# A change to a kernel

A Trainium2 kernel in raw Bass. Each change is traced through the code before it is run; then its result is given, and at the end why.

## The inputs

From the reference program:

~~~python
kernel_name = 'mk_gnn_resnorm_d2_gnn_r8_7e9587'
~~~

The reference program's inputs, by name, type and shape:

~~~text
x: float32 [12500, 96]
src: int32 [212500]
dst: int32 [212500]
edge_attr_96: float32 [212500, 96]
L0_gnn_W: float32 [96, 96]
L0_gnn_b: float32 [96]
L1_gnn_Wq: float32 [96, 96]
L1_gnn_bq: float32 [96]
L1_gnn_Wk: float32 [96, 96]
L1_gnn_bk: float32 [96]
L1_gnn_We: float32 [96, 96]
L1_gnn_be: float32 [96]
L1_gnn_Wv: float32 [96, 96]
L1_gnn_bv: float32 [96]
~~~

## The kernel

This version passes the check below. Parts that the changes do not touch are left out, as marked.

~~~python
from contextlib import ExitStack
import concourse.bass as bass
from concourse import mybir
from concourse.alu_op_type import AluOpType as ALU
FP32 = mybir.dt.float32
I32 = mybir.dt.int32
ACT = mybir.ActivationFunctionType
AX = mybir.AxisListType
DVE_ENGINE = mybir.EngineType.DVE
PE_ENGINE = mybir.EngineType.PE
POOL_ENGINE = mybir.EngineType.Pool
ACT_ENGINE = mybir.EngineType.Activation
SP_ENGINE = mybir.EngineType.SP
P = 128
NODES, EDGES, D, HEADS = 12500, 212500, 96, 8
HD = D // HEADS
NT = -(-NODES // P)
ET = -(-EDGES // P)
G = 4
NG = -(-ET // G)
TAIL_ROWS = -(-(EDGES - (ET - 1) * P) // 32) * 32
WIN = 64
CT = 4
CN = CT * P
NC = -(-NT // CT)
PER = -(-(CN * EDGES) // (NODES * G * P))
LAG = 4
RINGC = 4
RN = RINGC * CN
SW = RN + WIN
SLOTS = RINGC * CT
W0 = 2 * D
R0 = 8
R1 = 6
RO = 4
RE = 4
QA = 3
XP = 7
XN = NT // XP
W1 = D + HEADS
TINY = 1e-37
LIMIT = 64.0
EPS_MSG, EPS_LN, EPS_Z, CLIP = 1e-7, 1e-5, 1e-6, 5.0
def tiles_of_group(g):
    return min(G, ET - g * G)
def tiles_of_chunk(c):
    return min(CT, NT - c * CT)
def last_group(c):
    return min(PER * (c + 1) + LAG, NG - 1)
def build(nc, x, src_pt, dst_pt, first, ids, edge_t, w0, wqkv, we, out):
    ctx = ExitStack()
    with ctx:
        def sb(name, shape, dt=FP32):
            return ctx.enter_context(nc.sbuf_tensor(name, shape, dt))
        def ps(name, shape, dt=FP32):
            return ctx.enter_context(nc.psum_tensor(name, shape, dt))
        def sem(name):
            return ctx.enter_context(nc.semaphore(name))
        query = nc.dram_tensor("query", (NT * P + P, D), FP32, kind="Internal").ap()
        key_value = nc.dram_tensor("key_value", (NT * P, 2 * D), FP32, kind="Internal").ap()
        state0 = nc.dram_tensor("state0", (NT * P, 3 * D), FP32, kind="Internal").ap()
        state1 = nc.dram_tensor("state1", (NT * P, W1), FP32, kind="Internal").ap()
        projection = nc.dram_tensor("projection", (P, D), FP32, kind="Internal").ap()
        x1 = sb("x1", [P, NT, D])
        sums0 = sb("sums0", [P, SLOTS * W0])
        sums1 = sb("sums1", [W1, SW])
        rows = sb("rows", [P, R1, G, 2 * D])
        src_i = sb("src_i", [P, NG * G], I32)
        rel = sb("rel", [P, NG, G])
        lane = sb("lane", [P, NG, G])
        base = sb("base", [P, NG], I32)
        slot = sb("slot", [1, NG], I32)
        halves = sb("halves", [1, NG, 2], I32)
        done_to = sb("done_to", [P, (NG // PER + 2) * PER], I32)
        ahead = sb("ahead", [P, NG])
        relu = sb("relu", [P, 2, G, D])
        ex = sb("ex", [P, 2, G, 2 * D])
        onehot = sb("onehot", [P, RO, G, P])
        onehot_t = sb("onehot_t", [P, 2, 2, P])
        ea = sb("ea", [D + 1, RE, G, P])
        qw = sb("qw", [P, RE, 2 * D])
        prod = sb("prod", [P, 2, G, D])
        score = sb("score", [P, 2, G, HEADS])
        vals = sb("vals", [P, 2, G, W1])
        merged = sb("merged", [P, CT, D])
        mt = sb("mt", [D + 1, CN])
        x1t = sb("x1t", [D + 1, CN])
        qkv = sb("qkv", [P, 2, CT, 3 * D])
        ys = sb("ys", [P, CT, D])
        outs = sb("outs", [P, 2, CT, D])
        bn = sb("bn", [P, CT, 6])
        mv = sb("mv", [P, CT, 2])
        inv = sb("inv", [P, CT])
        std = sb("std", [P, CT])
        zr = sb("zr", [P, CT, HEADS])
        iota_i = sb("iota_i", [P, P], I32)
        iota_w = sb("iota_w", [P, P])
        ident = sb("ident", [P, P])
        zeros = sb("zeros", [P, 3 * D])
        ones = sb("ones", [1, P])
        w0_sb = sb("w0_sb", [D + 1, D])
        wqkv_sb = sb("wqkv_sb", [D + 1, 3 * D])
        we_sb = sb("we_sb", [D + 1, D])
        xmax = sb("xmax", [P, XP])
        both = sb("both", [P, 2])
        lim = sb("lim", [P, 4])
        top1 = sb("top1", [1, 4])
        gneg = sb("gneg", [P, 1])
        flag = sb("flag", [1, 1], I32)
        xr = rows[:, :, :, :].rearrange("p a b c -> p (a b c)")[:, 0:R0 * G * D].rearrange(
            "p (a b c) -> p a b c", b=G, c=D)
        dst_i = qkv[:, :, :, :].rearrange("p a b c -> p (a b c)")[:, 0:NG * G].bitcast(I32)
        line = qkv[0:1, :, :, :].rearrange("p a b c -> p (a b c)")
        e_ids = line[:, 0:2 * P].bitcast(I32)
        e_state, e_row, e_diff, e_query, e_proj, e_prod = (
            line[:, lo * D:hi * D] for lo, hi in ((3, 6), (6, 8), (8, 10), (10, 11), (11, 12), (12, 13)))
        onehot1 = onehot[:, :, :, :].rearrange("p a b c -> p (a b c)")[:, 0:RO * G * WIN].rearrange(
            "p (a b c) -> p a b c", b=G, c=WIN)
        banks = ps("banks", [P, 8, 512])
        ps_sum0 = [banks[:, b, 0:W0] for b in range(2)]
        ps_mt = banks[0:D, 6, :]
        ps_y = banks[:, 2, 0:CT * D].rearrange("p (a b) -> p a b", b=D)
        ps_xt = banks[0:D, 3, :]
        ps_qkv = [banks[:, 4 + b, 0:3 * D] for b in range(2)]
        ps_misc = banks[:, 7, :]
        ps_e = [banks[:, b, 0:G * D] for b in range(2)]
        ps_q = [banks[:, 2 + b, 0:G * D] for b in range(2)]
        ps_t = banks[:, 4, 0:2 * P]
        ps_sum1 = [banks[0:W1, 5 + b, 0:WIN] for b in range(2)]
        ps_z = banks[:, 7, 0:CT * W1].rearrange("p (a b) -> p a b", b=W1)
        s_src = [sem(f"s_src{b}") for b in range(2)]
        s_dst = sem("s_dst")
        s_x = [sem(f"s_x{b}") for b in range(XP)]
        s_w = sem("s_w")
        s_const = sem("s_const")
        s_init = sem("s_init")
        s_dve = sem("s_dve")
        s_both = sem("s_both")
        s_flat = sem("s_flat")
        s_top = sem("s_top")
        s_spread = sem("s_spread")
        s_gneg = sem("s_gneg")
        s_flag = sem("s_flag")
        s_wi = sem("s_wi")
        s_row = [sem(f"s_row{r}") for r in range(R0)]
        s_relu = sem("s_relu")
        s_exp = sem("s_exp")
        s_p = sem("s_p")
        s_oh = sem("s_oh")
        s_sum = sem("s_sum")
        s_add = sem("s_add")
        s_zero = sem("s_zero")
        s_back0 = sem("s_back0")
        s_ma = sem("s_ma")
        s_msg = sem("s_msg")
        s_mtr = sem("s_mtr")
        s_mt = sem("s_mt")
        s_yx = sem("s_yx")
        s_y = sem("s_y")
        s_bn = sem("s_bn")
        s_ag = sem("s_ag")
        s_ve = sem("s_ve")
        s_var = sem("s_var")
        s_std = sem("s_std")
        s_norm = sem("s_norm")
        s_xtr = sem("s_xtr")
        s_x1t = sem("s_x1t")
        s_qkv = sem("s_qkv")
        s_ev = sem("s_ev")
        s_kvw = [sem(f"s_kvw{b}") for b in range(2)]
        s_pad = sem("s_pad")
        s_row1 = [sem(f"s_row1_{r}") for r in range(R1)]
        s_ea = [sem(f"s_ea{r}") for r in range(RE)]
        s_qw = [sem(f"s_qw{r}") for r in range(RE)]
        s_oh1 = sem("s_oh1")
        s_tr1 = sem("s_tr1")
        s_oht = sem("s_oht")
        s_ee = sem("s_ee")
        s_qe = sem("s_qe")
        s_pk = sem("s_pk")
        s_pe = sem("s_pe")
        s_red = sem("s_red")
        s_clip = sem("s_clip")
        s_exp1 = sem("s_exp1")
        s_vals = sem("s_vals")
        s_sum1 = sem("s_sum1")
        s_add1 = sem("s_add1")
        s_zero1 = sem("s_zero1")
        s_back1 = sem("s_back1")
        s_fold1 = sem("s_fold1")
        s_z = sem("s_z")
        s_zr = sem("s_zr")
        s_quot = sem("s_quot")
        s_res = sem("s_res")
        s_bn1 = sem("s_bn1")
        s_ag1 = sem("s_ag1")
        s_ve1 = sem("s_ve1")
        s_var1 = sem("s_var1")
        s_std1 = sem("s_std1")
        s_y2 = sem("s_y2")
        s_out = [sem(f"s_out{b}") for b in range(2)]
        s_prep = sem("s_prep")
        s_eids = sem("s_eids")
        s_load = sem("s_load")
        s_one = sem("s_one")
        s_diff = sem("s_diff")
        s_eexp = sem("s_eexp")
# ... lines 208 to 221 left out
        def irregular(engine, kind):
            engine.wait_ge(s_flag, 1)
            return nc.values_load_multi_w_load_instructions(
                flag[0:1, 0:1], engines=[kind], min_val=0, max_val=1,
                skip_runtime_bounds_check_because="it is 0 or 1")[1][0]
        def group_values(kind, table, g, top):
            n = min(4, NG - g)
            return nc.values_load_multi_w_load_instructions(
                table[0:1, g:g + n], engines=[kind], min_val=0, max_val=top,
                skip_runtime_bounds_check_because=why)[1]
        def ring(c):
            return (c % RINGC) * CN
        def slots(c, n):
            lo = (c % RINGC) * CT * W0
            return sums0[:, lo:lo + n * W0].rearrange("p (k c) -> p k c", c=W0)
# ... lines 237 to 239 left out
            def store_tables(c):
                b, n = c % 2, tiles_of_chunk(c)
                sp.wait_ge(s_ev, c * CT + n)
                lo, hi = c * CN, c * CN + n * P
                sp.dma_start(query[lo:hi, :].rearrange("(k p) c -> p k c", p=P),
                             qkv[:, b, 0:n, 0:D]).then_inc(s_kvw[b], 16)
                sp.dma_start(key_value[lo:hi, :].rearrange("(k p) c -> p k c", p=P),
                             qkv[:, b, 0:n, D:3 * D]).then_inc(s_kvw[b], 16)
            def store_out(c):
                b, n = c % 2, tiles_of_chunk(c)
                sp.wait_ge(s_y2, c + 1)
                sp.dma_start(out[:, c * CT:c * CT + n, :], outs[:, b, 0:n, :]).then_inc(s_out[b], 16)
            def tables_written():
                for b in range(2):
                    sp.wait_ge(s_kvw[b], 32 * ((NC + 1 - b) // 2))
# ... lines 255 to 288 left out
                def load_edges(g):
                    r, n = g % RE, tiles_of_group(g)
                    if g >= RE:
                        sp.wait_ge(s_ee, g - RE + 1)
                    sp.dma_start(ea[0:D, r, 0:n, :], edge_t[g].rearrange("c (k e) -> c k e", e=P)[:, 0:n, :]
                                 ).then_inc(s_ea[r], 16)
                def load_queries(g, node):
                    r = g % RE
                    if g >= RE:
                        sp.wait_ge(s_qe, g - RE + 1)
                    for half in range(2):
                        sp.dma_start(qw[half * WIN:(half + 1) * WIN, r, half * D:(half + 1) * D],
                                     query[bass.ds(node, WIN), :]).then_inc(s_qw[r], 16)
# ... lines 302 to 321 left out
                sp.nop(nofuse=True)
            with sp.If(irregular(sp, SP_ENGINE)):
                flat0 = state0.rearrange("(k p) c -> p k c", p=P)
                flat1 = state1.rearrange("(k p) c -> p k c", p=P)
                sp.dma_start(flat0, zeros[:, :].unsqueeze(1).to_broadcast([P, NT, 3 * D])).then_inc(s_prep, 16)
                sp.dma_start(flat1, zeros[:, 0:W1].unsqueeze(1).to_broadcast([P, NT, W1])).then_inc(s_prep, 16)
                sp.wait_ge(s_prep, 32)
                edge_by_edge([(e_row[:, 0:D], x, "src"), (e_state, state0, "dst")], s_eids, s_load, s_new,
                             s_store, state0, e_state)
                for c in range(NC):
                    lo, n = c * CN, tiles_of_chunk(c)
                    if c >= RINGC:
                        sp.wait_ge(s_zero, c - RINGC + 2)
                    sp.dma_start(slots(c, n), state0[lo:lo + n * P, D:3 * D].rearrange("(k p) c -> p k c", p=P)
                                 ).then_inc(s_back0, 16)
                    store_tables(c)
                tables_written()
                def project(g, k):
                    sp.dma_start(ea[0:D, 0, 0, :], edge_t[bass.ds(g, 1)].rearrange("a c n -> (a c) n")
                                 [:, k * P:(k + 1) * P]).then_inc(s_tin1, 16)
                    sp.wait_ge(s_pcp, g * G + (k + 1))
                    sp.nop(nofuse=True)
                    sp.dma_start(projection, prod[:, 0, 0, :]).then_inc(s_pst, 16)
                    sp.wait_ge(s_pst, g * (16 * G) + 16 * (k + 1))
                    sp.nop(nofuse=True)
                edge_by_edge([(e_row, key_value, "src"), (e_query, query, "dst"), (e_state[:, 0:W1], state1, "dst"),
                              (e_proj, projection, "edge")], s_eids1, s_load1, s_new1, s_store1, state1,
                             e_state[:, 0:W1], project)
                for c in range(NC):
                    lo, n = c * CN, tiles_of_chunk(c) * P
                    if c >= RINGC:
                        sp.wait_ge(s_zero1, c - RINGC + 2)
                    with nc.allow_non_contiguous_dma(reason="the ordered path turns its rows over"):
                        sp.dma_start(sums1[:, ring(c):ring(c) + n],
                                     state1[lo:lo + n, :].rearrange("n c -> c n")).then_inc(s_back1, 16)
                    store_out(c)
                sp.nop(nofuse=True)
            for b in range(2):
                sp.wait_ge(s_out[b], 16 * ((NC + 1 - b) // 2))
        @block.gpsimd
        def _(pool):
            pool.iota(iota_i[:, :], pattern=[[1, P]], base=0, channel_multiplier=0).then_inc(s_const, 1)
            pool.memset(ident[:, :], 1.0).then_inc(s_const, 1)
            pool.wait_ge(s_const, 2)
            pool.affine_select(out=ident[:, :], in_=ident[:, :], compare_op=ALU.is_equal, fill=0.0,
                               base=0, pattern=[[-1, P]], channel_multiplier=1).then_inc(s_const, 1)
            pool.iota(done_to[:, :], pattern=[[CN, NG // PER + 2], [0, PER]], base=-CN,
                      channel_multiplier=0).then_inc(s_const, 1)
            def gather(g, r, to, table, s):
                for u in range(tiles_of_group(g)):
                    n = TAIL_ROWS if g * G + u == ET - 1 else P
                    pool.indirect_dma_start(
                        out=to[0:n, r, u, :], out_offset=None, in_=table,
                        in_offset=bass.IndirectOffsetOnAxis(ap=src_i[0:n, g * G + u:g * G + u + 1], axis=0)
                    ).then_inc(s, 16)
            pool.wait_ge(s_src[0], 16)
            for g in range(R0):
                gather(g, g, xr, x, s_row[g])
            pool.wait_ge(s_src[1], 16)
            with pool.If(1 - irregular(pool, POOL_ENGINE)):
                for g in range(R0, NG):
                    pool.wait_ge(s_relu, g - R0 + 1)
                    gather(g, g % R0, xr, x, s_row[g % R0])
                for b in range(2):
                    pool.wait_ge(s_kvw[b], 32 * ((NC + 1 - b) // 2))
                for g in range(NG):
                    if g >= R1:
                        pool.wait_ge(s_vals, g - R1 + 1)
                    gather(g, g % R1, rows, key_value, s_row1[g % R1])
                pool.nop(nofuse=True)
        @block.tensor
        def _(pe):
            pe.wait_ge(s_const, 4)
            pe.wait_ge(s_both, 2)
            for j in range(2):
                last = nc.tensor.transpose(ps_misc[0:1, j * P:(j + 1) * P], both[:, j:j + 1], ident[:, :])
            last.then_inc(s_flat, 1)
            pe.wait_ge(s_top, 1)
            pe.wait_ge(s_init, 1)
            nc.tensor.matmul(ps_misc[:, 2 * P:2 * P + 1], ones[:, :], top1[:, 2:3], start=True,
                             stop=True).then_inc(s_spread, 1)
            pe.wait_ge(s_wi, 1)
            pe.wait_ge(s_w, 48)
            def turn_merged(c):
                pe.wait_ge(s_msg, c + 1)
                if c:
                    pe.wait_ge(s_mt, c)
                for u in range(tiles_of_chunk(c)):
                    last = nc.tensor.transpose(ps_mt[:, u * P:(u + 1) * P], merged[:, u, :], ident[:, :])
                last.then_inc(s_mtr, 1)
            def nodes_out(c):
                pe.wait_ge(s_mt, c + 1)
                if c:
                    pe.wait_ge(s_yx, c)
                for u in range(tiles_of_chunk(c)):
                    last = nc.tensor.matmul(ps_y[:, u, :], mt[:, u * P:(u + 1) * P], w0_sb[:, :], start=True, stop=True)
                last.then_inc(s_y, 1)
            def turn_nodes(c):
                pe.wait_ge(s_norm, c + 1)
                if c:
                    pe.wait_ge(s_x1t, c)
                for u in range(tiles_of_chunk(c)):
                    last = nc.tensor.transpose(ps_xt[:, u * P:(u + 1) * P], x1[:, c * CT + u, :], ident[:, :])
                last.then_inc(s_xtr, 1)
            def project_nodes(c):
                pe.wait_ge(s_x1t, c + 1)
                for u in range(tiles_of_chunk(c)):
                    k = c * CT + u
                    if k >= 2:
                        pe.wait_ge(s_ev, k - 1)
                    nc.tensor.matmul(ps_qkv[k % 2], x1t[:, u * P:(u + 1) * P], wqkv_sb[:, :],
                                     start=True, stop=True).then_inc(s_qkv, 1)
            def turn_sums(c, n_added):
                pe.wait_ge(s_add1, n_added)
                if c and c % RINGC == 0:
                    pe.wait_ge(s_fold1, c // RINGC)
                if c:
                    pe.wait_ge(s_quot, c)
                for u in range(tiles_of_chunk(c)):
                    lo = ring(c) + u * P
                    last = nc.tensor.transpose(ps_z[:, u, :], sums1[:, lo:lo + P], ident[0:W1, 0:W1])
                last.then_inc(s_z, 1)
            with pe.If(1 - irregular(pe, PE_ENGINE)):
                def sum_rows(g):
                    b, r, n = g % 2, g % RO, tiles_of_group(g)
                    pe.wait_ge(s_oh, g + 1)
                    pe.wait_ge(s_p, g + 1)
                    if g >= 2:
                        pe.wait_ge(s_add, g - 1)
                    for u in range(n):
                        last = nc.tensor.matmul(ps_sum0[b], onehot[:, r, u, :], ex[:, b, u, :],
                                                start=u == 0, stop=u == n - 1)
                    last.then_inc(s_sum, 1)
                def node_stages(at):
                    for c in range(NC):
                        if last_group(c) + 1 == at:
                            turn_merged(c)
                        if last_group(c) + 3 == at:
                            nodes_out(c)
                        if last_group(c) + 7 == at:
                            turn_nodes(c)
                        if last_group(c) + 8 == at:
                            project_nodes(c)
                for g in range(NG):
                    sum_rows(g)
                    node_stages(g - 1)
                for at in range(NG - 1, NG + 9):
                    node_stages(at)
                pe.wait_ge(s_add, NG)
                pe.wait_ge(s_norm, NC)
                pe.wait_ge(s_x1t, NC)
                pe.wait_ge(s_ev, NT)
                def edge_products(g):
                    b, r = g % 2, g % RE
                    pe.wait_ge(s_ea[r], 16 * (g // RE + 1))
                    if g >= 2:
                        pe.wait_ge(s_pe, g - 1)
                    for u in range(tiles_of_group(g)):
                        last = nc.tensor.matmul(ps_e[b][:, u * D:(u + 1) * D], ea[:, r, u, :], we_sb[:, :],
                                                start=True, stop=True)
                    last.then_inc(s_ee, 1)
                def query_rows(g):
                    b, r = g % 2, g % RE
                    pe.wait_ge(s_oht, g + 1)
                    pe.wait_ge(s_qw[r], 32 * (g // RE + 1))
                    if g >= 2:
                        pe.wait_ge(s_pk, g - 1)
                    for j in range(2):
                        last = nc.tensor.matmul(ps_q[b][:, 2 * j * D:2 * (j + 1) * D], onehot_t[:, b, j, :],
                                                qw[:, r, :], start=True, stop=True)
                    last.then_inc(s_qe, 1)
                def turn_onehot(g):
                    pe.wait_ge(s_oh1, g + 1)
                    if g:
                        pe.wait_ge(s_oht, g)
                    for j in range(2):
                        last = nc.tensor.transpose(
                            ps_t[:, j * P:(j + 1) * P],
                            onehot1[:, g % RO, 2 * j:2 * j + 2, :].rearrange("p a b -> p (a b)"), ident[:, :])
                    last.then_inc(s_tr1, 1)
                def sum_values(g):
                    b, n = g % 2, tiles_of_group(g)
                    pe.wait_ge(s_vals, g + 1)
                    if g >= 2:
                        pe.wait_ge(s_add1, g - 1)
                    for u in range(n):
                        last = nc.tensor.matmul(ps_sum1[b], vals[:, b, u, :], onehot1[:, g % RO, u, :],
                                                start=u == 0, stop=u == n - 1)
                    last.then_inc(s_sum1, 1)
                turn_onehot(0)
                edge_products(0)
                query_rows(0)
                turn_onehot(1)
                for g in range(NG + 1):
                    if g + 1 < NG:
                        edge_products(g + 1)
                        query_rows(g + 1)
                    if g + 2 < NG:
                        turn_onehot(g + 2)
                    if g:
                        sum_values(g - 1)
                    for c in range(NC):
                        if last_group(c) + 3 == g:
                            turn_sums(c, last_group(c) + 1)
                for c in range(NC):
                    if last_group(c) + 3 > NG:
                        turn_sums(c, last_group(c) + 1)
                pe.nop(nofuse=True)
            with pe.If(irregular(pe, PE_ENGINE)):
                for c in range(NC):
                    turn_merged(c)
                    nodes_out(c)
                    turn_nodes(c)
                    project_nodes(c)
                with pe.Fori(0, NG * G) as t:
                    pe.wait_ge(s_tin1, t * 16 + 16)
                    nc.tensor.matmul(ps_e[0][:, 0:D], ea[:, 0, 0, :], we_sb[:, :], start=True,
                                     stop=True).then_inc(s_proj, 1)
                for c in range(NC):
                    pe.wait_ge(s_back1, 16 * (c + 1))
                    turn_sums(c, 0)
                pe.nop(nofuse=True)
        @block.scalar
        def _(act):
            def copy_merged(c):
                n = tiles_of_chunk(c) * P
                act.wait_ge(s_mtr, c + 1)
                if c:
                    act.wait_ge(s_y, c)
                nc.scalar.copy(mt[0:D, 0:n], ps_mt[:, 0:n]).then_inc(s_mt, 1)
            def root(c):
                n = tiles_of_chunk(c)
                act.wait_ge(s_var, c + 1)
                if c:
                    act.wait_ge(s_norm, c)
                nc.scalar.activation(std[:, 0:n], inv[:, 0:n], ACT.Sqrt).then_inc(s_std, 1)
            def copy_turned(c):
                n = tiles_of_chunk(c) * P
                act.wait_ge(s_xtr, c + 1)
                if c:
                    act.wait_ge(s_qkv, c * CT)
                nc.scalar.copy(x1t[0:D, 0:n], ps_xt[:, 0:n]).then_inc(s_x1t, 1)
            def copy_projected(c):
                if c >= 2:
                    act.wait_ge(s_kvw[c % 2], 32 * (c // 2))
                for u in range(tiles_of_chunk(c)):
                    k = c * CT + u
                    act.wait_ge(s_qkv, k + 1)
                    nc.scalar.copy(qkv[:, c % 2, u, :], ps_qkv[k % 2]).then_inc(s_ev, 1)
            def root1(c):
                n = tiles_of_chunk(c)
                act.wait_ge(s_var1, c + 1)
                nc.scalar.activation(std[:, 0:n], inv[:, 0:n], ACT.Sqrt).then_inc(s_std1, 1)
            with act.If(1 - irregular(act, ACT_ENGINE)):
                def relu_rows(g):
                    b, r, n = g % 2, g % R0, tiles_of_group(g)
                    act.wait_ge(s_row[r], 16 * G * (g // R0) + 16 * n)
                    if g >= 2:
                        act.wait_ge(s_p, g - 1)
                    nc.scalar.activation(relu[:, b, 0:n, :], xr[:, r, 0:n, :], ACT.Relu).then_inc(s_relu, 1)
                def exp_rows(g):
                    b, n = g % 2, tiles_of_group(g)
                    act.wait_ge(s_relu, g + 1)
                    if g >= 2:
                        act.wait_ge(s_sum, g - 1)
                    nc.scalar.activation(ex[:, b, 0:n, 0:D], relu[:, b, 0:n, :], ACT.Exp,
                                         bias=gneg[:, :]).then_inc(s_exp, 1)
                def node_stages(at):
                    for c in range(NC):
                        if last_group(c) + 2 == at:
                            copy_merged(c)
                        if last_group(c) + 4 == at:
                            root(c)
                        if last_group(c) + 7 == at:
                            copy_turned(c)
                        if last_group(c) + 8 == at:
                            copy_projected(c)
                act.wait_ge(s_gneg, 1)
                relu_rows(0)
                for g in range(NG):
                    if g + 1 < NG:
                        relu_rows(g + 1)
                    exp_rows(g)
                    node_stages(g - 2)
                for at in range(NG - 2, NG + 9):
                    node_stages(at)
                def copy_onehot(g):
                    act.wait_ge(s_tr1, g + 1)
                    if g >= 2:
                        act.wait_ge(s_qe, g - 1)
                    nc.scalar.copy(onehot_t[:, g % 2, :, :].rearrange("p a b -> p (a b)"), ps_t).then_inc(s_oht, 1)
                def exp_scores(g):
                    b, n = g % 2, tiles_of_group(g)
                    act.wait_ge(s_clip, g + 1)
                    if g >= 2:
                        act.wait_ge(s_sum1, g - 1)
                    nc.scalar.activation(vals[:, b, 0:n, D:W1], score[:, b, 0:n, :], ACT.Exp).then_inc(s_exp1, 1)
                copy_onehot(0)
                copy_onehot(1)
                for g in range(NG):
                    if g + 2 < NG:
                        copy_onehot(g + 2)
                    exp_scores(g)
                    for c in range(NC):
                        if last_group(c) + 6 == g:
                            root1(c)
                for c in range(NC):
                    if last_group(c) + 6 >= NG:
                        root1(c)
                act.nop(nofuse=True)
            with act.If(irregular(act, ACT_ENGINE)):
                with act.Fori(0, NG * G * P) as n:
                    act.wait_ge(s_diff, n + 1)
                    nc.scalar.activation(e_diff, e_diff, ACT.Exp).then_inc(s_eexp, 1)
                for c in range(NC):
                    copy_merged(c)
                    root(c)
                    copy_turned(c)
                    copy_projected(c)
                with act.Fori(0, NG * G) as t:
                    act.wait_ge(s_proj, t + 1)
                    nc.scalar.copy(prod[:, 0, 0, :], ps_e[0][:, 0:D]).then_inc(s_pcp, 1)
                    with act.Fori(0, P) as u:
                        act.wait_ge(s_clip1, t * P + u + 1)
                        nc.scalar.activation(e_prod[:, 0:HEADS], e_prod[:, 0:HEADS], ACT.Exp).then_inc(s_eexp1, 1)
                for c in range(NC):
                    root1(c)
                act.nop(nofuse=True)
        @block.vector
        def _(dve):
            chain = [0]
            def link(ins):
                chain[0] += 1
                ins.then_inc(s_dve, 1)
                dve.wait_ge(s_dve, chain[0])
            V = nc.vector
            V.memset(zeros[:, :], 0.0)
            V.memset(ones[:, :], 1.0)
            V.memset(ea[D:D + 1, :, :, :], 1.0)
            V.memset(mt[D:D + 1, :], 1.0)
            V.memset(x1t[D:D + 1, :], 1.0)
            V.memset(qw[:, :, :], 0.0)
            V.memset(both[:, :], 0.0)
            V.memset(onehot[:, :, :, :], 0.0).then_inc(s_init, 1)
            V.memset(sums0[:, :], 0.0).then_inc(s_zero, 1)
            V.memset(sums1[:, :], 0.0).then_inc(s_zero1, 1)
            dve.wait_ge(s_const, 4)
            V.tensor_copy(iota_w[:, :], iota_i[:, :])
            dve.wait_ge(s_dst, 32)
            first_node = base[:, :].unsqueeze(2).to_broadcast([P, NG, G])
            V.tensor_scalar(slot[:, :], base[0:1, :], RN - 1, None, ALU.bitwise_and)
            half = V.tensor_scalar(halves[:, :, 0], base[0:1, :], WIN, None, ALU.add)
# ... lines 674 to 695 left out
            def make_onehot0(g):
                n = tiles_of_group(g)
                V.tensor_tensor(onehot[:, g % RO, 0:n, :], iota_w[:, :].unsqueeze(1).to_broadcast([P, n, P]),
                                lane[:, g, 0:n].unsqueeze(2).to_broadcast([P, n, P]), ALU.is_equal).then_inc(s_oh, 1)
            def make_onehot1(g):
                n = tiles_of_group(g)
                V.tensor_tensor(onehot1[:, g % RO, 0:n, :], iota_w[:, 0:WIN].unsqueeze(1).to_broadcast([P, n, WIN]),
                                rel[:, g, 0:n].unsqueeze(2).to_broadcast([P, n, WIN]), ALU.is_equal).then_inc(s_oh1, 1)
# ... lines 704 to 709 left out
            V.tensor_scalar(wqkv_sb[:, 0:D], wqkv_sb[:, 0:D], float(HD) ** -0.5, None, ALU.mult).then_inc(s_wi, 1)
            dve.wait_ge(s_flat, 1)
            link(V.tensor_reduce(top1[:, 0:2], ps_misc[0:1, 0:2 * P].rearrange("p (a b) -> p a b", b=P), AX.X, ALU.max))
            V.tensor_scalar(top1[:, 2:3], top1[:, 0:1], 0.0, -1.0, ALU.max, ALU.mult).then_inc(s_top, 1)
            link(V.tensor_scalar(top1[:, 3:4], top1[:, 0:1], LIMIT, None, ALU.is_gt))
            V.tensor_tensor(flag[:, :], top1[:, 3:4], top1[:, 1:2], ALU.max).then_inc(s_flag, 1)
            dve.wait_ge(s_spread, 1)
            V.tensor_copy(gneg[:, :], ps_misc[:, 2 * P:2 * P + 1]).then_inc(s_gneg, 1)
            def messages(c):
                n = tiles_of_chunk(c)
                total, weighted = slots(c, n)[:, :, 0:D], slots(c, n)[:, :, D:W0]
                to = merged[:, 0:n, :]
                if c:
                    dve.wait_ge(s_mtr, c)
                V.tensor_scalar(to, total, TINY, None, ALU.max).then_inc(s_ma, 1)
                dve.wait_ge(s_ma, 3 * c + 1)
                V.reciprocal(to, to).then_inc(s_ma, 1)
                dve.wait_ge(s_ma, 3 * c + 2)
                V.tensor_tensor(to, to, weighted, ALU.mult).then_inc(s_ma, 1)
                dve.wait_ge(s_ma, 3 * c + 3)
                V.tensor_tensor(to, to, x1[:, c * CT:c * CT + n, :], ALU.add).then_inc(s_msg, 1)
                V.memset(slots(c, n), 0.0).then_inc(s_zero, 1)
            def node_stats(c):
                n = tiles_of_chunk(c)
                dve.wait_ge(s_y, c + 1)
                if c:
                    dve.wait_ge(s_norm, c)
                V.tensor_tensor(ys[:, 0:n, :], ps_y[:, 0:n, :], x1[:, c * CT:c * CT + n, :], ALU.add).then_inc(s_yx, 1)
                dve.wait_ge(s_yx, c + 1)
                for u in range(n):
                    last = V.bn_stats(bn[:, u, :], ys[:, u, :])
                last.then_inc(s_bn, 1)
                dve.wait_ge(s_bn, c + 1)
                for u in range(n):
                    last = V.bn_aggr(mv[:, u, :], bn[:, u, :])
                last.then_inc(s_ag, 1)
                dve.wait_ge(s_ag, c + 1)
                V.tensor_scalar(inv[:, 0:n], mv[:, 0:n, 1], EPS_LN, None, ALU.add).then_inc(s_ve, 1)
                dve.wait_ge(s_ve, c + 1)
                V.reciprocal(inv[:, 0:n], inv[:, 0:n]).then_inc(s_var, 1)
            def node_norm(c):
                dve.wait_ge(s_std, c + 1)
                for u in range(tiles_of_chunk(c)):
                    last = V.tensor_scalar(x1[:, c * CT + u, :], ys[:, u, :], mv[:, u, 0:1], std[:, u:u + 1],
                                           ALU.subtract, ALU.mult)
                last.then_inc(s_norm, 1)
            def quotients(c):
                n = tiles_of_chunk(c)
                o = ring(c)
                dve.wait_ge(s_z, c + 1)
                V.memset(sums1[:, o:o + n * P], 0.0).then_inc(s_zero1, 1)
                V.tensor_scalar(zr[:, 0:n, :], ps_z[:, 0:n, D:W1], EPS_Z, None, ALU.add).then_inc(s_zr, 1)
                dve.wait_ge(s_zr, 2 * c + 1)
                V.reciprocal(zr[:, 0:n, :], zr[:, 0:n, :]).then_inc(s_zr, 1)
                dve.wait_ge(s_zr, 2 * c + 2)
                V.tensor_tensor(ys[:, 0:n, :].rearrange("p k (h d) -> p k h d", d=HD),
                                ps_z[:, 0:n, 0:D].rearrange("p k (h d) -> p k h d", d=HD),
                                zr[:, 0:n, :].unsqueeze(3).to_broadcast([P, n, HEADS, HD]), ALU.mult).then_inc(s_quot, 1)
                dve.wait_ge(s_quot, c + 1)
                V.tensor_tensor(ys[:, 0:n, :], ys[:, 0:n, :], x1[:, c * CT:c * CT + n, :], ALU.add).then_inc(s_res, 1)
            def out_stats(c):
                n = tiles_of_chunk(c)
                dve.wait_ge(s_res, c + 1)
                for u in range(n):
                    last = V.bn_stats(bn[:, u, :], ys[:, u, :])
                last.then_inc(s_bn1, 1)
                dve.wait_ge(s_bn1, c + 1)
                for u in range(n):
                    last = V.bn_aggr(mv[:, u, :], bn[:, u, :])
                last.then_inc(s_ag1, 1)
                dve.wait_ge(s_ag1, c + 1)
                V.tensor_scalar(inv[:, 0:n], mv[:, 0:n, 1], EPS_LN, None, ALU.add).then_inc(s_ve1, 1)
                dve.wait_ge(s_ve1, c + 1)
                V.reciprocal(inv[:, 0:n], inv[:, 0:n]).then_inc(s_var1, 1)
            def out_norm(c):
                dve.wait_ge(s_std1, c + 1)
                if c >= 2:
                    dve.wait_ge(s_out[c % 2], 16 * (c // 2))
                for u in range(tiles_of_chunk(c)):
                    last = V.tensor_scalar(outs[:, c % 2, u, :], ys[:, u, :], mv[:, u, 0:1], std[:, u:u + 1],
                                           ALU.subtract, ALU.mult)
                last.then_inc(s_y2, 1)
            with dve.If(1 - irregular(dve, DVE_ENGINE)):
                def weigh_rows(g):
                    b, n = g % 2, tiles_of_group(g)
                    dve.wait_ge(s_exp, g + 1)
                    V.scalar_tensor_tensor(out=ex[:, b, 0:n, D:2 * D], in0=relu[:, b, 0:n, :], scalar=EPS_MSG,
                                           in1=ex[:, b, 0:n, 0:D], op0=ALU.add, op1=ALU.mult).then_inc(s_p, 1)
                def add_rows(g, low, high):
                    dve.wait_ge(s_sum, g + 1)
                    if g:
                        dve.wait_ge(s_add, g)
                    else:
                        dve.wait_ge(s_zero, 1)
                    acc = sums0[0:WIN, bass.ds(low, W0)]
                    V.tensor_tensor(acc, acc, ps_sum0[g % 2][0:WIN, :], ALU.add)
                    acc = sums0[WIN:P, bass.ds(high, W0)]
                    V.tensor_tensor(acc, acc, ps_sum0[g % 2][WIN:P, :], ALU.add).then_inc(s_add, 1)
                def node_stages(at):
                    for c in range(NC):
                        if last_group(c) == at:
                            dve.wait_ge(s_add, at + 1)
                            messages(c)
                        if last_group(c) + 4 == at:
                            node_stats(c)
                        if last_group(c) + 6 == at:
                            node_norm(c)
                make_onehot0(0)
                make_onehot0(1)
                for g in range(NG + 1):
                    if g < NG:
                        weigh_rows(g)
                    if g + 2 < NG:
                        if g >= 2:
                            dve.wait_ge(s_sum, g - 1)
                        make_onehot0(g + 2)
                    if g:
                        if (g - 1) % 2 == 0:
                            m = 2 * min(2, NG - g + 1)
                            ats = nc.values_load_multi_w_load_instructions(
                                halves[0:1, g - 1:g - 1 + m // 2, :].rearrange("p a b -> p (a b)"),
                                engines=[DVE_ENGINE], min_val=0, max_val=(SLOTS - 1) * W0,
                                skip_runtime_bounds_check_because=why)[1]
                        k = 2 * ((g - 1) % 2)
                        add_rows(g - 1, ats[k], ats[k + 1])
                        node_stages(g - 1)
                for at in range(NG, NG + 7):
                    node_stages(at)
                def key_products(g):
                    b, r, n = g % 2, g % R1, tiles_of_group(g)
                    dve.wait_ge(s_row1[r], 16 * G * (g // R1) + 16 * n)
                    dve.wait_ge(s_qe, g + 1)
                    V.tensor_tensor(prod[:, b, 0:n, :], rows[:, r, 0:n, 0:D],
                                    ps_q[b][:, 0:n * D].rearrange("p (a b) -> p a b", b=D), ALU.mult).then_inc(s_pk, 1)
                def weigh_values(g):
                    b, r, n = g % 2, g % R1, tiles_of_group(g)
                    dve.wait_ge(s_exp1, g + 1)
                    V.tensor_tensor(vals[:, b, 0:n, 0:D].rearrange("p a (h d) -> p a h d", d=HD),
                                    rows[:, r, 0:n, D:2 * D].rearrange("p a (h d) -> p a h d", d=HD),
                                    vals[:, b, 0:n, D:W1].unsqueeze(3).to_broadcast([P, n, HEADS, HD]),
                                    ALU.mult).then_inc(s_vals, 1)
                def edge_scores(g):
                    b, n = g % 2, tiles_of_group(g)
                    dve.wait_ge(s_pk, g + 1)
                    V.tensor_tensor(prod[:, b, 0:n, :], prod[:, b, 0:n, :],
                                    ps_e[b][:, 0:n * D].rearrange("p (a b) -> p a b", b=D), ALU.mult).then_inc(s_pe, 1)
                def add_values(g, at):
                    dve.wait_ge(s_sum1, g + 1)
                    if g:
                        dve.wait_ge(s_add1, g)
                    else:
                        dve.wait_ge(s_zero1, 1)
                    acc = sums1[:, bass.ds(at, WIN)]
                    V.tensor_tensor(acc, acc, ps_sum1[g % 2], ALU.add).then_inc(s_add1, 1)
                def head_sums(g):
                    b, n = g % 2, tiles_of_group(g)
                    dve.wait_ge(s_pe, g + 1)
                    V.tensor_reduce(score[:, b, 0:n, :], prod[:, b, 0:n, :].rearrange("p a (h d) -> p a h d", d=HD),
                                    AX.X, ALU.add).then_inc(s_red, 1)
                def clip_scores(g):
                    b, n = g % 2, tiles_of_group(g)
                    dve.wait_ge(s_red, g + 1)
                    V.tensor_scalar(score[:, b, 0:n, :], score[:, b, 0:n, :], -CLIP, CLIP, ALU.max,
                                    ALU.min).then_inc(s_clip, 1)
                def fold_ring1(c):
                    dve.wait_ge(s_add1, last_group(c) + 1)
                    link(V.tensor_tensor(sums1[:, 0:WIN], sums1[:, 0:WIN], sums1[:, RN:SW], ALU.add))
                    V.memset(sums1[:, RN:SW], 0.0).then_inc(s_fold1, 1)
                def out_stages(at):
                    for c in range(NC):
                        if last_group(c) == at and c and c % RINGC == 0:
                            fold_ring1(c)
                        if last_group(c) + 2 == at:
                            quotients(c)
                        if last_group(c) + 3 == at:
                            out_stats(c)
                        if last_group(c) + 5 == at:
                            out_norm(c)
# ... lines 888 to 913 left out
            with dve.If(irregular(dve, DVE_ENGINE)):
                top, weight, weighted = (e_state[:, k * D:(k + 1) * D] for k in range(3))
                m = e_row[:, 0:D]
                with dve.Fori(0, NG * G * P) as n:
                    dve.wait_ge(s_load, n * 32 + 32)
                    V.tensor_scalar(m, m, 0.0, EPS_MSG, ALU.max, ALU.add).then_inc(s_one, 1)
                    dve.wait_ge(s_one, n * 5 + 1)
                    V.tensor_tensor(e_prod, top, m, ALU.max).then_inc(s_one, 1)
# ... lines 922 to 965 left out
def kernel(x, src, dst, edge_attr_96, L0_gnn_W, L0_gnn_b, L1_gnn_Wq, L1_gnn_bq, L1_gnn_Wk, L1_gnn_bk,
# ... lines 967 to 991 left out
    aps = [nc.dram_tensor(k, v.shape, mybir.dt.from_np(v.dtype), kind="ExternalInput").ap()
           for k, v in arrays.items()]
    out = nc.dram_tensor("out", (P, NT, D), FP32, kind="ExternalOutput").ap()
# ... lines 995 to 998 left out
~~~

## The check

Each version is built for the chip and then run in the instruction-level simulator with its race detector on. The run must end, and the outputs must be finite and agree with the reference within bounds. A version can fail by a data race, a semaphore race, a deadlock, NaN or inf, wrong values, a read of memory that it has not written, or a refusal by the build. The simulator fills memory that was never written with NaN and refuses most reads of bytes that still belong to an earlier tile.

## Change 1, to the kernel above

~~~diff
--- before.py
+++ after.py
@@ -73,7 +73,6 @@
         halves = sb("halves", [1, NG, 2], I32)
         done_to = sb("done_to", [P, (NG // PER + 2) * PER], I32)
         ahead = sb("ahead", [P, NG])
-        relu = sb("relu", [P, 2, G, D])
         ex = sb("ex", [P, 2, G, 2 * D])
         onehot = sb("onehot", [P, RO, G, P])
         onehot_t = sb("onehot_t", [P, 2, 2, P])
@@ -118,7 +117,8 @@
             "p (a b c) -> p a b c", b=G, c=WIN)
         banks = ps("banks", [P, 8, 512])
         ps_sum0 = [banks[:, b, 0:W0] for b in range(2)]
-        ps_mt = banks[0:D, 6, :]
+        ps_mt = banks[0:D, 2, :]
+        ps_relu = [banks[:, 6 + b, 0:G * D].rearrange("p (a b) -> p a b", b=D) for b in range(2)]
         ps_y = banks[:, 2, 0:CT * D].rearrange("p (a b) -> p a b", b=D)
         ps_xt = banks[0:D, 3, :]
         ps_qkv = [banks[:, 4 + b, 0:3 * D] for b in range(2)]
@@ -405,14 +405,12 @@
             def turn_merged(c):
                 pe.wait_ge(s_msg, c + 1)
                 if c:
-                    pe.wait_ge(s_mt, c)
+                    pe.wait_ge(s_yx, c)
                 for u in range(tiles_of_chunk(c)):
                     last = nc.tensor.transpose(ps_mt[:, u * P:(u + 1) * P], merged[:, u, :], ident[:, :])
                 last.then_inc(s_mtr, 1)
             def nodes_out(c):
                 pe.wait_ge(s_mt, c + 1)
-                if c:
-                    pe.wait_ge(s_yx, c)
                 for u in range(tiles_of_chunk(c)):
                     last = nc.tensor.matmul(ps_y[:, u, :], mt[:, u * P:(u + 1) * P], w0_sb[:, :], start=True, stop=True)
                 last.then_inc(s_y, 1)
@@ -578,13 +576,13 @@
                     act.wait_ge(s_row[r], 16 * G * (g // R0) + 16 * n)
                     if g >= 2:
                         act.wait_ge(s_p, g - 1)
-                    nc.scalar.activation(relu[:, b, 0:n, :], xr[:, r, 0:n, :], ACT.Relu).then_inc(s_relu, 1)
+                    nc.scalar.activation(ps_relu[b][:, 0:n, :], xr[:, r, 0:n, :], ACT.Relu).then_inc(s_relu, 1)
                 def exp_rows(g):
                     b, n = g % 2, tiles_of_group(g)
                     act.wait_ge(s_relu, g + 1)
                     if g >= 2:
                         act.wait_ge(s_sum, g - 1)
-                    nc.scalar.activation(ex[:, b, 0:n, 0:D], relu[:, b, 0:n, :], ACT.Exp,
+                    nc.scalar.activation(ex[:, b, 0:n, 0:D], ps_relu[b][:, 0:n, :], ACT.Exp,
                                          bias=gneg[:, :]).then_inc(s_exp, 1)
                 def node_stages(at):
                     for c in range(NC):
@@ -793,7 +791,7 @@
                 def weigh_rows(g):
                     b, n = g % 2, tiles_of_group(g)
                     dve.wait_ge(s_exp, g + 1)
-                    V.scalar_tensor_tensor(out=ex[:, b, 0:n, D:2 * D], in0=relu[:, b, 0:n, :], scalar=EPS_MSG,
+                    V.scalar_tensor_tensor(out=ex[:, b, 0:n, D:2 * D], in0=ps_relu[b][:, 0:n, :], scalar=EPS_MSG,
                                            in1=ex[:, b, 0:n, 0:D], op0=ALU.add, op1=ALU.mult).then_inc(s_p, 1)
                 def add_rows(g, low, high):
                     dve.wait_ge(s_sum, g + 1)
~~~

### Trace

1. Hunks in order.
 - SBUF tensor `relu` is removed.
 - `ps_mt` moves from bank 6 to bank 2. New `ps_relu[b]` lies in banks 6 and 7, shape [128, 4, 96].
 - `turn_merged` waits on `s_yx` ≥ c instead of `s_mt` ≥ c. `nodes_out` drops its `s_yx` wait.
 - `relu_rows` writes `ps_relu`; `exp_rows` reads it.
 - `weigh_rows` reads it as `in0`.

2. Shape and legality. G*D = 384 fp32 = 1536 bytes, inside one 2 KiB bank. ScalarE writes and reads fp32 there, which the Trainium skill (PSUM) allows. The skill warns that a VectorE instruction may take only one tensor input from PSUM; in `weigh_rows`, `in1=ex[:, b, 0:n, 0:D]` and the output are SBUF, so there is one. The `rearrange` has the form of `ps_y`. SBUF use shrinks. The printed uses of `relu` are all replaced; left-out lines cannot be checked for the name.

3. Who else holds banks 6 and 7 before the edge loop? Bank 7 is `ps_misc`: PE transposes, the spread matmul, a DVE `tensor_reduce`, then `V.tensor_copy(gneg...)` incrementing `s_gneg`. The reduce is followed by `link`, and the spread matmul waits on `s_top`, issued after it. ACT does `act.wait_ge(s_gneg, 1)` before `relu_rows(0)`, so the first bank 7 write, `relu_rows(1)`, follows all printed `ps_misc` accesses. Bank 6 has no printed earlier use now that `ps_mt` left.

4. Ring of two in `ps_relu`. Group 0: ACT writes bank 6, `s_relu` = 1. `relu_rows(1)` writes bank 7, then `exp_rows(0)` waits `s_relu` ≥ 1 and reads bank 6. DVE `weigh_rows(0)` waits `s_exp` ≥ 1 and reads bank 6 while ACT may be writing or reading bank 7 only. `relu_rows(2)` waits `s_p` ≥ 1, i.e. weigh 0 complete. Group 200: bank 6, waits `s_p` ≥ 199, weigh 198 complete, which itself followed exp 198. Group 415 (NG = 416) has n = 1, bank 7, waits `s_p` ≥ 414, weigh 413. Each reader takes exactly the 0:n just written. Can ACT and DVE meet in one bank? After exp g, ACT's next access to that bank is relu g+2, gated by `s_p` ≥ g+1. No collision.

5. Later owners: `ps_sum1` uses banks 5 and 6, `ps_z` bank 7. PE waits `s_add` ≥ 416 first. Add 415 needs `s_sum`, whose `sum_rows` needed `s_p` ≥ 416. All relu reads are complete before those matmuls, and the groups begin with `start=u == 0`. Closed.

6. Bank 2, shared by `ps_mt` and `ps_y`. For c: transposes write; `copy_merged` reads after `s_mtr`, increments `s_mt`; `nodes_out` waits `s_mt` ≥ c+1, so it overwrites only copied data. DVE reads `ps_y` after `s_y` ≥ c+1 and increments `s_yx`. `turn_merged(c+1)` waits `s_yx` ≥ c+1. Thus the sequence transpose, ACT copy, matmul, DVE read is strict. The dropped `s_mt` wait is implied: PE already waited for it in `nodes_out(c)`. Clearing written-bits across the bank harms nothing, because each output is a single matmul or transpose and none accumulates. Phase two's `ps_q` in bank 2 follows PE's `s_norm` ≥ 25, hence the last `s_yx`.

7. Does the earlier `s_yx` wait close a cycle? PER = 17, NC = 25. `last_group`: c=0 gives 21, c=1 gives 38, c=12 gives 225, c=23 gives 412, c=24 gives 415. For c=1, PE stage 39 needs DVE stage 25, which needs `nodes_out(0)` from PE stage 24. For c=12 it is stage 226 against 212.
 The tight pair is 23/24: PE stage 415 does `nodes_out(23)`, stage 416 does `turn_merged(24)` waiting `s_yx` ≥ 24. DVE `node_stats(23)` runs at stage 416, after `messages(24)` at 415, which needs `s_add` ≥ 416 (all `sum_rows` precede PE stage 415) and `s_mtr` ≥ 24 (PE stage 413). It also needs `s_norm` ≥ 23, from stage 401. ACT's `copy_merged(23)` is at 414, `root(23)` at 416, `copy_merged(24)` at 417; root waits for `node_stats(23)`, not for `turn_merged(24)`. No cycle.

8. Ordered path: PE runs turn, out, nodes, project per c. `turn_nodes(c-1)` waits `s_norm` ≥ c, which follows `s_yx` ≥ c in the printed stage functions. The new wait adds nothing there. DVE's own loop is left out.

9. Weighing: arithmetic is unchanged, and every moved access is ordered. The riskiest is `turn_merged` overwriting bank 2, closed by `pe.wait_ge(s_yx, c)`; next is relu into bank 7, closed by `act.wait_ge(s_gneg, 1)`. Forecast: the version passes.

Verdict before the run: it passes the check (chance of passing: 90 in 100).

### Result

The version passed the check. It also gave the right result on a Trainium2 chip.

## Why change 1 passed

A near version deadlocked:

~~~text
DeadlockException: Deadlock detected!
simulate(): machine quiescent with 9 timeline(s) still parked — deadlock:
  Core 0: PE waits for ACT, ACT waits for PE.
  The program has branches, so an instruction said to be still to come may never run.
  Core 0: PE is stuck at I-20084 (Matmult, kernel.py:409): s_x1t (Sem150) is 23 and must be >= 24. ACT I-32782 (TensorCopy, kernel.py:561) would add 1, but comes 3 instructions after I-32778, where ACT is stuck; 26 more instructions would add to it.
[cut]
~~~

From that version to this one:

~~~diff
--- before.py
+++ after.py
@@ -118,4 +118,5 @@
         banks = ps("banks", [P, 8, 512])
         ps_sum0 = [banks[:, b, 0:W0] for b in range(2)]
+        ps_mt = banks[0:D, 2, :]
         ps_relu = [banks[:, 6 + b, 0:G * D].rearrange("p (a b) -> p a b", b=D) for b in range(2)]
         ps_y = banks[:, 2, 0:CT * D].rearrange("p (a b) -> p a b", b=D)
@@ -405,12 +406,10 @@
                 pe.wait_ge(s_msg, c + 1)
                 if c:
-                    pe.wait_ge(s_x1t, c)
+                    pe.wait_ge(s_yx, c)
                 for u in range(tiles_of_chunk(c)):
-                    last = nc.tensor.transpose(ps_xt[:, u * P:(u + 1) * P], merged[:, u, :], ident[:, :])
+                    last = nc.tensor.transpose(ps_mt[:, u * P:(u + 1) * P], merged[:, u, :], ident[:, :])
                 last.then_inc(s_mtr, 1)
             def nodes_out(c):
                 pe.wait_ge(s_mt, c + 1)
-                if c:
-                    pe.wait_ge(s_yx, c)
                 for u in range(tiles_of_chunk(c)):
                     last = nc.tensor.matmul(ps_y[:, u, :], mt[:, u * P:(u + 1) * P], w0_sb[:, :], start=True, stop=True)
@@ -418,5 +417,6 @@
             def turn_nodes(c):
                 pe.wait_ge(s_norm, c + 1)
-                pe.wait_ge(s_mt, c + 1)
+                if c:
+                    pe.wait_ge(s_x1t, c)
                 for u in range(tiles_of_chunk(c)):
                     last = nc.tensor.transpose(ps_xt[:, u * P:(u + 1) * P], x1[:, c * CT + u, :], ident[:, :])
@@ -547,5 +547,5 @@
                 if c:
                     act.wait_ge(s_y, c)
-                nc.scalar.copy(mt[0:D, 0:n], ps_xt[:, 0:n]).then_inc(s_mt, 1)
+                nc.scalar.copy(mt[0:D, 0:n], ps_mt[:, 0:n]).then_inc(s_mt, 1)
             def root(c):
                 n = tiles_of_chunk(c)
~~~

The easiest place to break was `turn_merged(24)`, because its chunk ends only three groups after chunk 23: `last_group(23)` = 412 and `last_group(24)` = 415. On the PE queue `nodes_out(23)` runs at stage 415, `turn_merged(24)` at 416 and `turn_nodes(23)` at 419.

The near version put the merged transposes in `ps_xt` and made `turn_merged` wait on `s_x1t` ≥ c. For c = 24 that count comes from `copy_turned(23)`, which needs `turn_nodes(23)`, three PE stages behind the waiting instruction. The message agrees: PE is stuck with `s_x1t` at 23 needing 24, and ACT I-32782 would add it. ACT is parked earlier, likely in `copy_merged(24)` on `s_mtr`; the message does not name its wait.

This version uses bank 2 and `pe.wait_ge(s_yx, c)`. `s_yx` = 24 comes from `node_stats(23)`, which needs `nodes_out(23)`, already issued. The same wait protects bank 2: its next transpose follows the DVE read of `ps_y`.

The deciding rule is from the code: a wait must be met by work that no instruction behind it on its own queue feeds. `relu` in banks 6 and 7 is held by `s_p` and `s_gneg`.

The trace in hindsight. The forecast was right. Step 7 decided it: it picked the 23/24 pair and followed `s_yx` ≥ 24 back to PE stage 415, one stage before the wait. Its group numbers and stages recount correctly, as do those of steps 3, 5 and 6.

Step 4 has one false remark: "while ACT may be writing or reading bank 7 only". During `weigh_rows(0)` ACT's next `ps_relu` access is `relu_rows(2)`, parked on `s_p` ≥ 1, and `exp_rows(1)` stands behind it; bank 7 is untouched. The conclusion stands.

Steps 2 and 8 leaned on left-out lines, a remaining use of `relu` and the DVE ordered loop. The pass settles the name; whether the run took the ordered path is not shown.

To carry over. When two matmul stages are moved into one PSUM bank and a wait is replaced, check at the closest pair of chunks, here the shortened last one, that the awaited increment depends on nothing behind the wait on the same queue.
